# Transformer encoder layer over image tokens with two-dimensional relative position bias

A Trainium2 kernel in raw Bass, and a series of changes to it. Each change is traced through the code, then its result is given.

The kernel computes an encoder layer for 8 images of 30 × 30 tokens: attention with 8 heads and a relative position bias, then an output projection, two layer norms and a GELU feed-forward. `prepare` splits operands into upper and lower `F32R` parts, so that a product is summed from three matmul passes, and it builds the bias table in `dram["skew"]`. `attention` loops over images, heads and 8 tiles: the tensor engine fills `s1` with first scores for the row maxima and `st` with exact scores, while the vector, scalar and gpsimd engines add bias, exponentiate and split. `feed_forward` runs 20 token tiles of 360 with two `res` slots, through `front`, a `body` per tile and a `tail`. Every engine has its own program, and explicit semaphores with `wait_ge` order the sharing inside a block.

## The inputs

The reference program's inputs, by name, type and shape:

~~~text
x: float32 [8, 30, 30, 512]
L0_conv_w_q: float32 [512, 512]
L0_conv_b_q: float32 [512]
L0_conv_w_k: float32 [512, 512]
L0_conv_b_k: float32 [512]
L0_conv_w_v: float32 [512, 512]
L0_conv_b_v: float32 [512]
L0_conv_w_o: float32 [512, 512]
L0_conv_b_o: float32 [512]
L0_conv_dist_bias: float32 [60, 8]
L0_conv_dir_bias: float32 [16, 8]
L0_conv_ln1_g: float32 [512]
L0_conv_ln1_b: float32 [512]
L0_conv_w1: float32 [512, 2048]
L0_conv_b1: float32 [2048]
L0_conv_w2: float32 [2048, 512]
L0_conv_b2: float32 [512]
L0_conv_ln2_g: float32 [512]
L0_conv_ln2_b: float32 [512]
~~~

## The kernel

This version passes the check below. Parts that the changes do not touch are left out, as marked.

~~~python
from contextlib import ExitStack
import concourse.bass as bass
from concourse import mybir
F32 = mybir.dt.float32
F32R = mybir.dt.float32r
I32 = mybir.dt.int32
ALU = mybir.AluOpType
ACT = mybir.ActivationFunctionType
P = 128
IMAGES, GRID, D = 8, 30, 512
S = GRID * GRID
NH = 8
DK = D // NH
FF = 2048
KC = D // P
PAIRS = NH // 2
FC = FF // P
LN_EPS = 1e-5
DISTS, DIRS = 60, 16
ROWS = 4
TILE = ROWS * GRID
TILES = -(-GRID // ROWS)
LAST = S - (TILES - 1) * TILE
SPAD = TILES * TILE
HALF = S // 2
SHIFTS = GRID + ROWS * (TILES - 1) + 2
UROWS, UCOLS = SHIFTS + ROWS - 1, 2 * GRID - 1
WINDOW = SHIFTS * GRID
SCALE = DK ** -0.5
def tile_rows(t):
    return TILE if t < TILES - 1 else LAST
def prepare(nc, dram, x_hi, x_lo, wv, v, k_hi1, q_hi2, ident, spread):
    with ExitStack() as ctx:
        def sb(name, shape, dt=F32):
            return ctx.enter_context(nc.sbuf_tensor(name, shape, dt))
        def sem(name):
            return ctx.enter_context(nc.semaphore(name))
        CH = 413
        NCH = UROWS * UCOLS // CH
# ... lines 40 to 44 left out
        u_ps = ctx.enter_context(nc.psum_tensor("u_ps", [P, 4, 512], F32))
# ... lines 46 to 59 left out
            def _(sp):
                sp.dma_start(table[0:DISTS, :], dram["dist_bias"]).then_inc(table_landed, 16)
                sp.dma_start(table[DISTS:DISTS + DIRS, :], dram["dir_bias"]).then_inc(table_landed, 16)
                sp.dma_start(onehot[:, :], dram["displacement_onehot"]).then_inc(table_landed, 16)
                for i, name in enumerate(("w_q", "w_k")):
                    for k in range(KC):
                        sp.dma_start(qk_split[:, :, i, 1, k].bitcast(F32),
                                     dram[name][k * P:(k + 1) * P, :].rearrange("p (c n) -> p c n", c=PAIRS))\
                          .then_inc(raw_landed[i], 16)
                with sp.Fori(0, KC) as k:
                    sp.dma_start(wv[:, 1, bass.ds(k, 1)].rearrange("p a n -> p (a n)").bitcast(F32),
                                 dram["w_v"][bass.ds(k * P, P), :]).then_inc(raw_landed[2], 16)
                with sp.Fori(0, KC) as k:
                    sp.dma_start(x_lo[:, bass.ds(k, 1)].rearrange("p a n -> p (a n)").bitcast(F32),
                                 dram["x_t"][bass.ds(k * P, P), 0:S]).then_inc(first_x_landed, 16)
                sp.wait_ge(u_copied, NCH)
                for w in range(GRID):
                    sp.dma_start(dram["skew"][:, w].rearrange("h (r c) -> h r c", c=GRID),
                                 u_view[:, :, GRID - 1 - w:2 * GRID - 1 - w]).then_inc(skew_stored, 16)
                sp.wait_ge(skew_stored, 16 * GRID)
            @block.scalar
            def _(act):
                for i in range(2):
                    act.wait_ge(raw_landed[i], 16 * KC)
                    for c in range(PAIRS):
                        nc.scalar.activation(qk_split[:, c, i, 0], qk_split[:, c, i, 1].bitcast(F32),
                                             ACT.Copy).then_inc(w_hi_done, 1)
                act.wait_ge(raw_landed[2], 16 * KC)
                nc.scalar.activation(wv[:, 0], wv[:, 1].bitcast(F32), ACT.Copy).then_inc(w_hi_done, 1)
                act.wait_ge(first_x_landed, 16 * KC)
                for k in range(KC):
                    nc.scalar.activation(x_hi[:, k], x_lo[:, k].bitcast(F32), ACT.Copy).then_inc(x_hi_done, 1)
                act.wait_ge(w_lo_done, 2 * PAIRS)
                act.dma_start(dram["qk_weights"].rearrange("c p n -> p c n"),
                              qk_split[:, :, :, :, :, :].rearrange("p c i s k n -> p c (i s k n)").bitcast(F32)).then_inc(split_stored, 16)
                act.wait_ge(split_stored, 16)
            @block.vector
            def _(dve):
                for j in range(NCH):
                    dve.wait_ge(u_ready, j + 1)
                    nc.vector.tensor_copy(u_sb[:, j * CH:(j + 1) * CH], u_ps[0:NH, j % 4, 0:CH]).then_inc(u_copied, 1)
                n = 0
                for i in range(2):
                    for c in range(PAIRS):
                        n += 1
                        dve.wait_ge(w_hi_done, n)
                        nc.vector.tensor_tensor(qk_split[:, c, i, 1], qk_split[:, c, i, 1].bitcast(F32),
                                                qk_split[:, c, i, 0].bitcast(F32), ALU.subtract).then_inc(w_lo_done, 1)
                dve.wait_ge(w_hi_done, n + 1)
                nc.vector.tensor_tensor(wv[:, 1], wv[:, 1].bitcast(F32), wv[:, 0].bitcast(F32),
                                        ALU.subtract).then_inc(w_lo_done, 1)
                for k in range(KC):
                    dve.wait_ge(x_hi_done, k + 1)
                    nc.vector.tensor_tensor(x_lo[:, k], x_lo[:, k].bitcast(F32), x_hi[:, k].bitcast(F32), ALU.subtract)
            @block.gpsimd
            def _(pool):
                nc.gpsimd.memset(ident[:, :], 0.0).then_inc(constant_step, 1)
                nc.gpsimd.memset(spread[:, :, :], -1.0).then_inc(constant_step, 1)
                pool.wait_ge(constant_step, 2)
                nc.gpsimd.affine_select(out=ident[:, :], in_=ident[:, :], compare_op=ALU.not_equal, fill=1.0,
                                        base=0, pattern=[[-1, TILE]], channel_multiplier=1).then_inc(constant_step, 1)
                flat = spread[:, :, :].rearrange("p a n -> p (a n)")
                nc.gpsimd.affine_select(out=flat, in_=flat, compare_op=ALU.is_ge, fill=0.0, base=0,
                                        pattern=[[1, SPAD]], channel_multiplier=-TILE).then_inc(constant_step, 1)
                pool.wait_ge(constant_step, 4)
                nc.gpsimd.affine_select(out=flat, in_=flat, compare_op=ALU.is_ge, fill=0.0, base=TILE - 1,
                                        pattern=[[-1, SPAD]], channel_multiplier=TILE)
                for t in range(TILES):
                    nc.gpsimd.memset(v[:, t, :, DK:DK + 1], 1.0)
                nc.gpsimd.memset(q_hi2[:, :, S:SPAD].bitcast(F32), 0.0).then_inc(constant_step, 1)
                pool.wait_ge(constant_step, 5)
                nc.gpsimd.memset(k_hi1[DK:DK + TILES, :, :].bitcast(F32), 1.0)
            @block.tensor
            def _(pe):
                pe.wait_ge(table_landed, 48)
                for j in range(NCH):
                    if j >= 4:
                        pe.wait_ge(u_copied, j - 3)
                    nc.tensor.matmul(u_ps[0:NH, j % 4, 0:CH], table[:, :], onehot[:, j * CH:(j + 1) * CH],
                                     start=True, stop=True).then_inc(u_ready, 1)
def attention(nc, dram, images, x_hi, x_lo, wv, v, k_hi1, q_hi2, ident, spread):
    with ExitStack() as ctx:
        def sb(name, shape, dt=F32):
            return ctx.enter_context(nc.sbuf_tensor(name, shape, dt))
        def ps(name):
            return ctx.enter_context(nc.psum_tensor(name, [P, 2, 512], F32))
        def sem(name):
            return ctx.enter_context(nc.semaphore(name))
        STEPS = NH * TILES
        RING = 4
# ... lines 150 to 185 left out
        biased = sem("biased")
        exped = sem("exped")
        pv_done = sem("pv_done")
        ctx_copied = sem("ctx_copied")
        ctx_stored = sem("ctx_stored")
        N = None
        FIRST = [[(N, N, N), (N, 0, N), (1, N, N), (2, N, 3), (4, N, N), (5, N, 6), (7, N, N), (N, N, N)],
                 [(N, N, N), (N, N, N), (N, 0, N), (1, N, N), (2, N, 3), (4, N, 5), (6, N, 7), (N, N, N)]]
        FIRST_V = [[], [], [0, 1], [2, 3], [4, 5], [6, 7], [], []]
        TURN_V = 6
        WEIGHED = [[0, 1, 1, 1, 1, 1, 1, 2], [1, 0, 1, 1, 1, 1, 1, 2]]
        def halves(a):
            return a.rearrange("p (t n) -> p t n", t=2)
        def window(h, rows, top):
            stop = top - S
            return halves(bias[0:rows, h, top:(stop if stop >= 0 else None):-1])
        def projected(h):
            return h // 2 + 1 if h % 2 == 0 and h // 2 + 1 < PAIRS else None
        def each_image(eng, image):
            with eng.Fori(0, images - 1) as b:
                image(b, True)
            image(images - 1, False)
        from_one = [x_split, qk_ready, v_ready, lo_split, max_spread, scores_ready, biased, pv_done, ctx_copied,
                    ctx_stored]
        with nc.Block() as block:
            @block.sync
            def _(sp):
                for counted in from_one:
                    sp.sem_inc(counted, 1)
        with nc.Block() as block:
            @block.sync
            def _(sp):
# ... lines 218 to 224 left out
                for a in range(ROWS):
                    o = (ROWS - 1 - a) * GRID
                    sp.dma_start(bias[a * GRID:(a + 1) * GRID, :, :],
                                 dram["skew"][:, :, o:o + WINDOW].rearrange("h w n -> w h n")).then_inc(bias_landed, 16)
                def image(b, has_next):
                    for c in range(1, PAIRS):
                        sp.wait_ge(qk_ready, b * (2 * PAIRS) + (2 * c + 1))
                        load_pair(c)
                    if has_next:
                        sp.wait_ge(v_ready, b * TILES + (TILES + 1))
                        sp.wait_ge(qk_ready, b * (2 * PAIRS) + (2 * PAIRS + 1))
                        load_pair(0)
                        with sp.Fori(0, KC) as k:
# ... lines 238 to 240 left out
            @block.gpsimd
            def _(pool):
                def lower_qk(b, h):
                    s, j, r = h % 2, h // 2 % 2, DK * (h % 2)
                    pool.wait_ge(hi_copied, b * NH + (h + 1))
                    nc.gpsimd.tensor_tensor(q_lom[0:DK, s, 0:S], q_f[r:r + DK, j], q_hi2[r:r + DK, s, 0:S].bitcast(F32),
                                            ALU.subtract).then_inc(q_lo_done, 1)
                    pool.wait_ge(q_lo_done, b * NH + (h + 1))
                    nc.gpsimd.tensor_tensor(k_hilo[DK:P, s], k_f[r:r + DK, j], k_hilo[r:r + DK, s].bitcast(F32),
                                            ALU.subtract).then_inc(lo_split, 1)
                    pool.wait_ge(lo_split, b * NH + (h + 2))
                def lower_x(b, k):
                    pool.wait_ge(x_upper_done, b * KC + (k + 1))
                    nc.gpsimd.tensor_tensor(x_lo[:, k], x_lo[:, k].bitcast(F32), x_hi[:, k].bitcast(F32),
                                            ALU.subtract).then_inc(x_split, 1)
                    pool.wait_ge(x_split, b * KC + (k + 2))
                def image(b, has_next):
                    lower_qk(b, 0)
                    for h in range(1, NH):
# ... lines 260 to 262 left out
                            lower_x(b, k)
                each_image(pool, image)
            @block.scalar
            def _(act):
                def stage(b, i, c):
                    act.wait_ge(qk_ready, b * (2 * PAIRS) + (2 * c + i + 2))
                    act.wait_ge(lo_split, b * NH + max(2 * c - 1, 1))
                    src = st[0] if c == 0 and i == 1 else s1
                    out = halves(q_f[:, c % 2, S - 1::-1]) if i == 0 else halves(k_f[:, c % 2])
                    nc.scalar.activation(out, src[:, :, 0:HALF], ACT.Identity, bias=b_qk[:, i, c:c + 1],
                                         scale=SCALE if i == 0 else 1.0).then_inc(qk_staged, 1)
                def upper(b, h, part):
                    s, j, r = h % 2, h // 2 % 2, DK * (h % 2)
                    if part == 0:
                        act.wait_ge(qk_staged, b * (2 * PAIRS) + (2 * (h // 2) + 2))
                        act.wait_ge(scores_ready, b * STEPS + (1 + (TILES * (h - 1) if h else 0)))
                        nc.scalar.activation(q_hi2[0:DK, s, 0:S], q_f[r:r + DK, j], ACT.Copy)
                        nc.scalar.activation(k_hilo[0:DK, s], k_f[r:r + DK, j], ACT.Copy).then_inc(head_hi, 1)
                    else:
                        nc.scalar.activation(q_hi2[DK:P, s, 0:S], q_f[r:r + DK, j], ACT.Copy)
                        if r:
                            nc.scalar.activation(k_hilo[DK:P, s], k_f[r:r + DK, j], ACT.Copy)
                        nc.scalar.activation(k_hi1[0:DK, s], k_f[r:r + DK, j], ACT.Copy).then_inc(hi_copied, 1)
# ... lines 286 to 304 left out
                def image(b, has_next):
                    stage(b, 0, 0)
                    stage(b, 1, 0)
                    upper(b, 0, 0)
                    upper(b, 0, 1)
                    for h in range(NH):
                        if h + 1 < NH:
                            upper(b, h + 1, 0)
                        for t in range(TILES):
                            exponentials(b, h, t)
                            if t < 2 and projected(h):
                                stage(b, t, projected(h))
                            if h and t == (0 if projected(h) else 1):
                                take_context(b, h - 1)
                            if t == 2 and h:
                                store_context(b, h - 1)
                            if t == 2 and h + 1 < NH:
                                upper(b, h + 1, 1)
                            if has_next and h == NH - 2 and 3 <= t < 3 + KC:
                                upper_x(b, t - 3)
                    take_context(b, NH - 1)
# ... lines 326 to 329 left out
            def _(dve):
                def take_v(b, t):
                    dve.wait_ge(v_ready, b * TILES + (t + 2))
                    m = tile_rows(t)
                    nc.vector.tensor_tensor(v[0:m, t, :, 0:DK], st[(t // 2 + 1) % 2][0:m, t % 2, :].rearrange("p (h n) -> p h n", n=DK),
                                            bv[0:m, :].rearrange("p (h n) -> p h n", n=DK), ALU.add).then_inc(v_staged, 1)
                def first_max(b, h, t):
                    top = (SHIFTS - ROWS + 1 - ROWS * t) * GRID + GRID - 1
                    for n in range(2):
                        dve.wait_ge(first_ready, b * (2 * STEPS) + (2 * (TILES * h + t) + n + 1))
                        dve.sem_inc(first_seen, 1)
                        nc.vector.tensor_tensor_reduce(s1[0:TILE, n, 0:HALF], s1[0:TILE, n, 0:HALF], window(h, TILE, top)[:, n],
                                                       1.0, -3e38, ALU.add, ALU.max, half_maxima[:, n, t:t + 1]).then_inc(maxed, 1)
                def join_max(b, h):
                    dve.wait_ge(maxed, b * (2 * STEPS) + 2 * TILES * (h + 1))
                    nc.vector.tensor_tensor(maxima[:, :], half_maxima[:, 0], half_maxima[:, 1], ALU.max).then_inc(max_joined, 1)
                def spread_max(b, h):
                    dve.wait_ge(turned, b * NH + (h + 1))
                    a = s1[0:TILES, 0:1, 0:TILE].to_broadcast([TILES, TILES, TILE])
                    nc.vector.tensor_tensor(q_lom[DK:DK + TILES, h % 2, :].rearrange("p (a n) -> p a n", a=TILES),
                                            a, spread[:, :, :], ALU.mult).then_inc(max_spread, 1)
                def add_bias(b, h, t):
                    s, m = TILES * h + t, tile_rows(t)
# ... lines 353 to 356 left out
                    nc.vector.tensor_tensor(halves(probs[0:m, s % RING, :]), st[s % 2][0:m, :, 0:HALF], window(h, m, top),
                                            ALU.add).then_inc(biased, 1)
                dve.wait_ge(small_landed, 48)
                dve.wait_ge(bias_landed, 16 * ROWS)
                def image(b, has_next):
# ... lines 362 to 366 left out
                            spread_max(b, 0)
                        take_v(b, t)
                        if t == TURN_V - 1:
                            join_max(b, 0)
                    for h in range(NH):
                        for t in range(TILES):
                            before, after, between = FIRST[projected(h) is not None][t] if h + 1 < NH else (N, N, N)
                            if t == TILES - 1 and h + 1 < NH:
                                spread_max(b, h + 1)
                            if before is not N:
                                first_max(b, h + 1, before)
                            add_bias(b, h, t)
                            for i in (after, between):
# ... lines 380 to 384 left out
            @block.tensor
            def _(pe):
                def project(b, i, c):
                    out = s1
                    if i == 0:
                        pe.wait_ge(wqk_landed, (b * PAIRS + (c + 1)) * 16)
                        if c == 0:
                            pe.wait_ge(x_split, b * KC + 1)
                        pe.wait_ge(max_spread, b * NH + max(2 * c, 1))
                    elif c == 0:
                        out = st[0]
                        pe.wait_ge(biased, b * STEPS + 1)
                    else:
                        pe.wait_ge(qk_staged, b * (2 * PAIRS) + (2 * c + 1))
                    for k in range(KC):
                        for w, xs in ((0, x_hi), (0, x_lo), (1, x_hi)):
                            for n in range(2):
                                mm = nc.tensor.matmul(out[:, n, 0:HALF], w_qk[:, i, w, k, :],
                                                      xs[:, k, n * HALF:(n + 1) * HALF],
                                                      start=(k == 0 and w == 0 and xs is x_hi),
                                                      stop=(k == KC - 1 and w == 1))
                    mm.then_inc(qk_ready, 1)
                def project_v(b, t, between):
                    m = tile_rows(t)
                    if t == 2:
                        pe.wait_ge(qk_staged, b * (2 * PAIRS) + 2)
                    if t < 4:
                        pe.wait_ge(biased, b * STEPS + 1)
# ... lines 413 to 422 left out
                    for i in between[1:]:
                        first_scores(b, 0, i)
                def first_scores(b, h, t):
                    s = h % 2
                    if t == 0:
                        pe.wait_ge(head_hi, b * NH + (h + 1))
                        pe.wait_ge(qk_staged, b * (2 * PAIRS) + min(2 * ((h + 1) // 2 + 1), 2 * PAIRS))
                        if h:
                            pe.wait_ge(max_spread, b * NH + (h + 1))
                    for n in range(2):
                        if t:
                            pe.wait_ge(maxed, b * (2 * STEPS) + (2 * (TILES * h + t) + n - 1))
                        nc.tensor.matmul(s1[0:TILE, n, 0:HALF], q_hi2[0:DK, s, t * TILE:(t + 1) * TILE],
                                              k_hilo[0:DK, s, n * HALF:(n + 1) * HALF], start=True, stop=True)\
                            .then_inc(first_ready, 1)
# ... lines 438 to 441 left out
                def scores(b, h, t):
                    s, m, i = h % 2, tile_rows(t), TILES * h + t
                    if t == 0:
                        pe.wait_ge(lo_split, b * NH + (h + 2))
                        pe.wait_ge(max_spread, b * NH + (h + 2))
                    if i < 2:
                        pe.wait_ge(v_staged, b * TILES + TILES)
# ... lines 449 to 458 left out
                    mm.then_inc(scores_ready, 1)
                def weigh_values(b, h, t, h_next=None, between=None):
                    m, i = tile_rows(t), TILES * h + t
                    pe.wait_ge(exped, b * STEPS + (i + 1))
# ... lines 463 to 465 left out
                        mm = nc.tensor.matmul(ct[0:DK + 1, n, 0:HALF], v[0:m, t, h], probs[0:m, i % RING, n * HALF:(n + 1) * HALF],
                                              start=(t == 0), stop=(t == TILES - 1))
                        if n == 0 and between is not N:
                            first_scores(b, h_next, between)
                    mm.then_inc(pv_done, 1)
                def image(b, has_next):
                    project(b, 1, 0)
                    for t in range(TILES):
                        if t == TURN_V:
                            turn_max(b, 0)
                        project_v(b, t, FIRST_V[t])
                    late = []
                    for h in range(NH):
                        for t in range(TILES):
                            before, after, between = FIRST[projected(h) is not None][t] if h + 1 < NH else (N, N, N)
                            if t == TILES - 1 and h + 1 < NH:
                                turn_max(b, h + 1)
                            if before is not N:
                                first_scores(b, h + 1, before)
                            scores(b, h, t)
                            late.append((h, t))
                            if t == 0 and projected(h):
                                project(b, 0, projected(h))
                            if after is not N:
                                first_scores(b, h + 1, after)
                            for u in range(WEIGHED[projected(h) is not None][t] if late[1:] else 0):
                                weigh_values(b, *late.pop(0), h + 1, between if not u else N)
                            if t == 1 and projected(h):
                                project(b, 1, projected(h))
                    if has_next:
                        project(b + 1, 0, 0)
                    for at in late:
                        weigh_values(b, *at)
                project(0, 0, 0)
                each_image(pe, image)
TOKENS = IMAGES * S
SUB = 120
SUBS = 3
TT = SUB * SUBS
NT = TOKENS // TT
NEWTON = 3
RSQRT_MAGIC = 0x5F3759DF
def feed_forward(nc, dram):
    with ExitStack() as ctx:
        def sb(name, shape, dt=F32):
            return ctx.enter_context(nc.sbuf_tensor(name, shape, dt))
        def ps(name, shape):
            return ctx.enter_context(nc.psum_tensor(name, shape, F32))
        def sem(name):
            return ctx.enter_context(nc.semaphore(name))
# ... lines 516 to 570 left out
        h_split = sem("h_split")
        y_step = sem("y_step")
        y_taken = sem("y_taken")
        scaled = sem("scaled")
        residual_ready = sem("residual_ready")
        out_ready = sem("out_ready")
        out_stored = [sem("out_stored_even"), sem("out_stored_odd")]
        LN_OPS = SUBS * 2 + 3 + 3 * NEWTON
        CONTEXT_AT, OUT_AT, NORM_AT, TURN_AT = 2, 6, 8, 13
        TURNED = [[]] * TURN_AT + [[0, 1, 2], [3]] + [[]] * (FC - TURN_AT - 2)
        TAKEN = [[]] * TURN_AT + [[0, 1], [2, 3]] + [[]] * (FC - TURN_AT - 2)
        def tiles(eng, front, body, tail):
            front(0, 0, 0)
            body(0, 0, 0, False, True)
            with eng.Fori(0, (NT - 2) // 2) as u:
                body(u * 2 + 1, u, 1, True, True)
                body(u * 2 + 2, u + 1, 0, True, True)
            body(NT - 1, (NT - 1) // 2, 1, True, False)
            tail(NT - 1, 1)
        def nothing(*_):
            return None
        with nc.Block() as block:
            @block.sync
            def _(sp):
                def load_context(t, c):
                    if c == 0:
                        sp.wait_ge(a_split, t * KC)
                    sp.wait_ge(ctx_split, t * KC + (c - 1 if c >= 2 else 0))
                    sp.sem_inc(sp_passed, 1)
                    sp.dma_start(c_raw[:, c % 2], dram["ctx"][c * P:(c + 1) * P, bass.ds(t * TT, TT)])\
                      .then_inc(ctx_landed[c % 2], 16)
                    for i in range(2):
                        sp.dma_start(c_inv[i * DK:(i + 1) * DK, c % 2],
                                     dram["inverse"][2 * c + i:2 * c + i + 1, bass.ds(t * TT, TT)].to_broadcast([DK, TT]))\
                          .then_inc(ctx_landed[c % 2], 16)
                def load_x(t, u, e):
                    sp.wait_ge(out_stored[e], u * 16)
                    sp.dma_start(res[:, e], dram["x"][bass.ds(t * TT, TT), :].rearrange("(s p) n -> p s n", p=SUB))\
                      .then_inc(x_landed[e], 16)
                def load_weights(n):
                    name, to, begin, end = weights[n]
                    with sp.Fori(begin, end) as k:
                        sp.dma_start(to[1][:, bass.ds(k, 1)].rearrange("p a n -> p (a n)").bitcast(F32),
                                     dram[name][bass.ds(k * P, P), :]).then_inc(weights_landed[n], 16)
                def front(t, u, e):
# ... lines 616 to 620 left out
                    for col, name in ((b1_col, "b1"), (g1_col, "ln1_g_col"), (be1_col, "ln1_b_col")):
                        sp.dma_start(col[:, :], dram[name]).then_inc(rows_landed, 16)
                    load_x(t, u, e)
                    sp.wait_ge(inverted, 1)
                    sp.dma_start(dram["inverse"].rearrange("h (a n) -> (h a) n", a=P // NH), sums[:, :])\
                      .then_inc(inverse_stored, 16)
                    load_weights(1)
                    sp.wait_ge(inverse_stored, 16)
                    load_context(t, 0)
                    load_context(t, 1)
                    load_weights(2)
                    load_context(t, 2)
                    load_context(t, 3)
                    for n in range(3, len(weights)):
                        load_weights(n)
                def store(t, e):
                    sp.wait_ge(out_ready, t + 1)
                    sp.dma_start(dram["out"][bass.ds(t * TT, TT), :].rearrange("(s p) n -> p s n", p=SUB), res[:, e])\
                      .then_inc(out_stored[e], 16)
                def body(t, u, e, has_prev, has_next):
                    if has_next:
                        for c in range(KC):
                            load_context(t + 1, c)
                    if has_prev:
                        store(t - 1, 1 - e)
                    if has_next:
                        load_x(t + 1, u + e, 1 - e)
                tiles(sp, front, body, store)
                sp.wait_ge(out_stored[0], NT // 2 * 16)
                sp.wait_ge(out_stored[1], NT // 2 * 16)
            @block.gpsimd
            def _(pool):
                def divide_context(t, e):
                    for c in range(KC):
                        pool.wait_ge(ctx_landed[c % 2], (t * 2 + (c // 2 + 1)) * 48)
                        nc.gpsimd.tensor_tensor(c_raw[:, c % 2], c_raw[:, c % 2], c_inv[:, c % 2], ALU.mult).then_inc(divided, 1)
                        pool.wait_ge(ctx_hi, t * KC + (c + 1))
                        nc.gpsimd.tensor_tensor(parts_t[e][1][:, c], c_raw[:, c % 2], parts_t[e][0][:, c].bitcast(F32),
                                                ALU.subtract).then_inc(ctx_split, 1)
                def bias_x(u, e):
                    pool.wait_ge(x_landed[e], (u + 1) * 16)
                    for s in range(SUBS):
                        nc.gpsimd.tensor_tensor(res[:, e, s], res[:, e, s], bo_row[:, :], ALU.add).then_inc(x_biased, 1)
                def scale_and_shift(n, e, g_row, b_row, done):
                    for s in range(SUBS):
                        nc.gpsimd.tensor_tensor(res[:, e, s], res[:, e, s], g_row[:, :], ALU.mult).then_inc(scaled, 1)
                    pool.wait_ge(scaled, n * SUBS + SUBS)
                    for s in range(SUBS):
                        i = nc.gpsimd.tensor_tensor(res[:, e, s], res[:, e, s], b_row[:, :], ALU.add)
                    i.then_inc(done, 1)
                def body(t, u, e, has_prev, has_next):
                    if has_next:
                        divide_context(t + 1, 1 - e)
                    if has_prev:
                        pool.wait_ge(normed2, t * SUBS)
                        scale_and_shift(t * 2, 1 - e, g2_row, be2_row, out_ready)
                    if has_next:
                        bias_x(u + e, 1 - e)
                        pool.wait_ge(turned, t * KC + 2 * KC)
                        scale_and_shift(t * 2 + 1, 1 - e, g1_row, be1_row, residual_ready)
                def first(t, u, e):
                    nc.gpsimd.memset(ident[:, :], 0.0).then_inc(ident_set, 1)
                    pool.wait_ge(ident_set, 1)
                    nc.gpsimd.affine_select(out=ident[:, :], in_=ident[:, :], compare_op=ALU.not_equal, fill=1.0,
                                            base=0, pattern=[[-1, SUB]], channel_multiplier=1).then_inc(ident_set, 1)
                    pool.wait_ge(rows_landed, 16 * 9)
                    nc.gpsimd.tensor_tensor(be1_row[:, :], be1_row[:, :], b2_row[:, :], ALU.add).then_inc(rows_added, 1)
                    divide_context(t, e)
                    bias_x(u, e)
                    pool.wait_ge(rows_added, 1)
                    pool.wait_ge(turned, KC)
                    scale_and_shift(0, e, g1_row, be1_row, residual_ready)
                def tail(t, e):
                    pool.wait_ge(normed2, NT * SUBS)
                    scale_and_shift(2 * NT - 1, e, g2_row, be2_row, out_ready)
                tiles(pool, first, body, tail)
            @block.scalar
            def _(act):
                def weights_upper(n):
                    _, to, begin, end = weights[n]
                    act.wait_ge(weights_landed[n], (end - begin) * 16)
                    nc.scalar.activation(to[0][:, begin:end], to[1][:, begin:end].bitcast(F32), ACT.Copy).then_inc(weights_hi, 1)
                def context_upper(t, e, c):
                    act.wait_ge(divided, t * KC + (c + 1))
                    nc.scalar.activation(parts_t[e][0][:, c], c_raw[:, c % 2], ACT.Copy).then_inc(ctx_hi, 1)
# ... lines 706 to 715 left out
                def gelu(t, f):
                    act.wait_ge(h_ready, t * FC + (f + 1))
                    act.wait_ge(h_split, t * FC + (f - 1 if f >= 2 else 0))
                    nc.scalar.activation(g[:, f % 2], h_ps[:, f % 2, 0:TT], ACT.Gelu, bias=b1_col[:, f:f + 1])\
                      .then_inc(g_done, 1)
                    act.wait_ge(y_step, t * FC + (f - 1 if f >= 2 else 0))
                    act.wait_ge(g_done, t * FC + (f + 1))
                    nc.scalar.activation(h_t[0][:, f % 2], g[:, f % 2], ACT.Copy).then_inc(h_hi, 1)
                def front(t, u, e):
                    for n in range(2):
                        weights_upper(n)
                    context_upper(t, e, 0)
                    context_upper(t, e, 1)
                    weights_upper(2)
                    context_upper(t, e, 2)
                    context_upper(t, e, 3)
                    for n in range(3, len(weights)):
                        weights_upper(n)
                    act.wait_ge(rows_landed, 16 * 9)
                    for c in range(KC):
                        take_turned(t, e, c)
                def body(t, u, e, has_prev, has_next):
                    for f in range(FC):
                        gelu(t, f)
                        if CONTEXT_AT <= f < CONTEXT_AT + KC and has_next:
                            context_upper(t + 1, 1 - e, f - CONTEXT_AT)
                        for c in TAKEN[f] if has_next else ():
                            take_turned(t + 1, 1 - e, c)
                tiles(act, front, body, nothing)
            @block.vector
            def _(dve):
# ... lines 747 to 749 left out
                def moments(q, e, s):
                    then(nc.vector.bn_stats(stats[:, :], res[:, e, s]), q, 2 * s + 1)
                    dve.sem_inc(ln_passed, 1)
                    then(nc.vector.bn_aggr(mean_var[:, s, :], stats[:, :]), q, 2 * s + 2)
                def inverse_roots(q):
                    n = 2 * SUBS
                    bits = root[:, :].bitcast(I32)
                    then(nc.vector.tensor_scalar(var[:, :], mean_var[:, :, 1], LN_EPS, None, ALU.add), q, n + 1)
                    then(nc.vector.tensor_scalar(bits, var[:, :].bitcast(I32), 1, None, ALU.logical_shift_right), q, n + 2)
                    then(nc.vector.tensor_scalar(bits, bits, -1.0, float(RSQRT_MAGIC), ALU.mult, ALU.add), q, n + 3)
                    n += 3
                    for _ in range(NEWTON):
                        then(nc.vector.tensor_tensor(step[:, :], root[:, :], root[:, :], ALU.mult), q, n + 1)
                        then(nc.vector.scalar_tensor_tensor(out=step[:, :], in0=step[:, :], scalar=-0.5, in1=var[:, :],
                                                            op0=ALU.mult, op1=ALU.mult), q, n + 2)
                        then(nc.vector.scalar_tensor_tensor(out=root[:, :], in0=step[:, :], scalar=1.5, in1=root[:, :],
                                                            op0=ALU.add, op1=ALU.mult), q, n + 3)
                        n += 3
                def normalise(e, done):
                    for s in range(SUBS):
                        nc.vector.tensor_scalar(res[:, e, s], res[:, e, s], mean_var[:, s, 0:1], root[:, s:s + 1],
                                                ALU.subtract, ALU.mult).then_inc(done, 1)
                def take_z(t, e, s):
                    dve.wait_ge(x_biased, t * SUBS + (s + 1))
                    dve.wait_ge(z_ready, t * SUBS + (s + 1))
                    nc.vector.tensor_tensor(res[:, e, s], z_ps[0:SUB, s, :], res[:, e, s], ALU.add).then_inc(z_taken, 1)
                    dve.wait_ge(z_taken, t * SUBS + (s + 1))
                def a_lower(t, e, c):
                    dve.wait_ge(a_hi, t * KC + (c + 1))
                    nc.vector.tensor_tensor(parts_t[e][1][:, c], c_raw[:, c % 2], parts_t[e][0][:, c].bitcast(F32),
                                            ALU.subtract).then_inc(a_split, 1)
# ... lines 781 to 784 left out
                def take_y(t, e):
                    dve.wait_ge(residual_ready, t + 1)
                    dve.wait_ge(y_step, t * FC + FC)
                    for s in range(SUBS):
                        nc.vector.tensor_tensor(res[:, e, s], y_ps[0:SUB, s, :], res[:, e, s], ALU.add).then_inc(y_taken, 1)
                def weights_lower(n):
                    dve.wait_ge(weights_hi, n + 1)
                    _, to, begin, end = weights[n]
                    nc.vector.tensor_tensor(to[1][:, begin:end], to[1][:, begin:end].bitcast(F32),
                                            to[0][:, begin:end].bitcast(F32), ALU.subtract).then_inc(weights_lo, 1)
                def front(t, u, e):
                    dve.wait_ge(sums_landed, 16)
                    nc.vector.reciprocal(sums[:, :], sums[:, :]).then_inc(inverted, 1)
                    for n in range(3):
                        weights_lower(n)
                    for s in range(SUBS):
                        take_z(0, 0, s)
                        moments(0, 0, s)
                        if s < 2:
                            weights_lower(3 + s)
                    inverse_roots(0)
                    normalise(0, normed1)
                    for c in range(KC):
                        a_lower(0, 0, c)
                def body(t, u, e, has_prev, has_next):
                    for f in range(FC):
                        h_lower(t, f)
                        if not has_prev and f in (1, 3):
                            weights_lower(5 + f // 2)
                        if has_prev:
                            if f == 0:
                                dve.wait_ge(y_taken, t * SUBS)
                            if f < SUBS:
                                moments(t * 2, 1 - e, f)
                            if f == SUBS:
# ... lines 820 to 830 left out
                    take_y(t, e)
                def tail(t, e):
                    dve.wait_ge(y_taken, NT * SUBS)
                    for s in range(SUBS):
                        moments(NT * 2 - 1, e, s)
                    inverse_roots(NT * 2 - 1)
                    normalise(e, normed2)
                tiles(dve, front, body, tail)
            @block.tensor
            def _(pe):
                PASSES = ((0, 0), (0, 1), (1, 0))
                def project_out(t, e, s):
                    if s == 0:
                        pe.wait_ge(ctx_split, t * KC + KC)
# ... lines 845 to 859 left out
                def widen(t, e, f):
                    if f == 0:
                        pe.wait_ge(a_split, t * KC + KC)
                    pe.wait_ge(g_done, t * FC + (f - 1 if f >= 2 else 0))
                    for k in range(KC):
                        for x, w in ((0, 0), (1, 0), (0, 1)):
# ... lines 866 to 868 left out
                def narrow(t, f, first_tile):
# ... lines 870 to 878 left out
                    mm.then_inc(y_step, 1)
                def front(t, u, e):
                    pe.wait_ge(weights_lo, 1)
                    for s in range(SUBS):
                        project_out(0, 0, s)
                    pe.wait_ge(ident_set, 2)
                    for c in range(KC):
                        turn(0, 0, c)
                def body(t, u, e, has_prev, has_next):
                    for f in range(FC):
                        if not has_prev and f == 0:
                            pe.wait_ge(weights_lo, 3)
                        widen(t, e, f)
                        for c in TURNED[f] if has_next else ():
                            turn(t + 1, 1 - e, c)
                        if f:
                            narrow(t, f - 1, not has_prev)
                        if OUT_AT <= f < OUT_AT + SUBS and has_next:
                            project_out(t + 1, 1 - e, f - OUT_AT)
                    narrow(t, FC - 1, not has_prev)
                tiles(pe, front, body, nothing)
def build(nc, dram, images=IMAGES):
    with ExitStack() as ctx:
        def sb(name, shape, dt=F32):
            return ctx.enter_context(nc.sbuf_tensor(name, shape, dt))
# ... lines 904 to 928 left out
def kernel(**inputs):
# ... lines 930 to 947 left out
    dram = {name: nc.dram_tensor(name, a.shape, mybir.dt.from_np(a.dtype), kind="ExternalInput").ap()
            for name, a in arrays.items()}
    for name, shape in (("skew", (NH, GRID, UROWS * GRID)), ("qk_weights", (PAIRS, P, 4 * KC * P)),
                        ("ctx", (D, TOKENS)), ("sums", (NH, TOKENS)), ("inverse", (NH, TOKENS))):
        dram[name] = nc.dram_tensor(name, shape, F32, kind="Internal").ap()
    dram["out"] = nc.dram_tensor("out", (TOKENS, D), F32, kind="ExternalOutput").ap()
# ... lines 954 to 957 left out
~~~

## The check

Each version is built for the chip and then run in the instruction-level simulator with its race detector on. The run must end, and the outputs must be finite and agree with the reference within bounds. A version can fail by a data race (a PSUM bank conflict among them), a semaphore race, a deadlock, NaN or inf, wrong values, a read of memory that it has not written, or a refusal by the build. The simulator fills memory that was never written with NaN and refuses most reads of bytes that still belong to an earlier tile.

## Change 1, to the kernel above

~~~diff
--- before.py
+++ after.py
@@ -587,6 +587,13 @@
                 body(u * 2 + 2, u + 1, 0, True, True)
             body(NT - 1, (NT - 1) // 2, 1, True, False)
             tail(NT - 1, 1)
+        def scale_and_shift(eng, ops, n, e, g_row, b_row, done):
+            for s in range(SUBS):
+                ops.tensor_tensor(res[:, e, s], res[:, e, s], g_row[:, :], ALU.mult).then_inc(scaled, 1)
+            eng.wait_ge(scaled, n * SUBS + SUBS)
+            for s in range(SUBS):
+                i = ops.tensor_tensor(res[:, e, s], res[:, e, s], b_row[:, :], ALU.add)
+            i.then_inc(done, 1)
         def nothing(*_):
             return None
         with nc.Block() as block:
@@ -624,14 +631,13 @@
                     sp.wait_ge(inverted, 1)
                     sp.dma_start(dram["inverse"].rearrange("h (a n) -> (h a) n", a=P // NH), sums[:, :])\
                       .then_inc(inverse_stored, 16)
-                    load_weights(1)
                     sp.wait_ge(inverse_stored, 16)
                     load_context(t, 0)
                     load_context(t, 1)
-                    load_weights(2)
+                    load_weights(1)
                     load_context(t, 2)
                     load_context(t, 3)
-                    for n in range(3, len(weights)):
+                    for n in range(2, len(weights)):
                         load_weights(n)
                 def store(t, e):
                     sp.wait_ge(out_ready, t + 1)
@@ -661,23 +667,16 @@
                     pool.wait_ge(x_landed[e], (u + 1) * 16)
                     for s in range(SUBS):
                         nc.gpsimd.tensor_tensor(res[:, e, s], res[:, e, s], bo_row[:, :], ALU.add).then_inc(x_biased, 1)
-                def scale_and_shift(n, e, g_row, b_row, done):
-                    for s in range(SUBS):
-                        nc.gpsimd.tensor_tensor(res[:, e, s], res[:, e, s], g_row[:, :], ALU.mult).then_inc(scaled, 1)
-                    pool.wait_ge(scaled, n * SUBS + SUBS)
-                    for s in range(SUBS):
-                        i = nc.gpsimd.tensor_tensor(res[:, e, s], res[:, e, s], b_row[:, :], ALU.add)
-                    i.then_inc(done, 1)
                 def body(t, u, e, has_prev, has_next):
                     if has_next:
                         divide_context(t + 1, 1 - e)
                     if has_prev:
                         pool.wait_ge(normed2, t * SUBS)
-                        scale_and_shift(t * 2, 1 - e, g2_row, be2_row, out_ready)
+                        scale_and_shift(pool, nc.gpsimd, t * 2, 1 - e, g2_row, be2_row, out_ready)
                     if has_next:
                         bias_x(u + e, 1 - e)
                         pool.wait_ge(turned, t * KC + 2 * KC)
-                        scale_and_shift(t * 2 + 1, 1 - e, g1_row, be1_row, residual_ready)
+                        scale_and_shift(pool, nc.gpsimd, t * 2 + 1, 1 - e, g1_row, be1_row, residual_ready)
                 def first(t, u, e):
                     nc.gpsimd.memset(ident[:, :], 0.0).then_inc(ident_set, 1)
                     pool.wait_ge(ident_set, 1)
@@ -689,11 +688,8 @@
                     bias_x(u, e)
                     pool.wait_ge(rows_added, 1)
                     pool.wait_ge(turned, KC)
-                    scale_and_shift(0, e, g1_row, be1_row, residual_ready)
-                def tail(t, e):
-                    pool.wait_ge(normed2, NT * SUBS)
-                    scale_and_shift(2 * NT - 1, e, g2_row, be2_row, out_ready)
-                tiles(pool, first, body, tail)
+                    scale_and_shift(pool, nc.gpsimd, 0, e, g1_row, be1_row, residual_ready)
+                tiles(pool, first, body, nothing)
             @block.scalar
             def _(act):
                 def weights_upper(n):
@@ -722,14 +718,10 @@
                     act.wait_ge(g_done, t * FC + (f + 1))
                     nc.scalar.activation(h_t[0][:, f % 2], g[:, f % 2], ACT.Copy).then_inc(h_hi, 1)
                 def front(t, u, e):
-                    for n in range(2):
-                        weights_upper(n)
-                    context_upper(t, e, 0)
-                    context_upper(t, e, 1)
-                    weights_upper(2)
-                    context_upper(t, e, 2)
-                    context_upper(t, e, 3)
-                    for n in range(3, len(weights)):
+                    weights_upper(0)
+                    for c in range(KC):
+                        context_upper(t, e, c)
+                    for n in range(1, len(weights)):
                         weights_upper(n)
                     act.wait_ge(rows_landed, 16 * 9)
                     for c in range(KC):
@@ -795,22 +787,22 @@
                 def front(t, u, e):
                     dve.wait_ge(sums_landed, 16)
                     nc.vector.reciprocal(sums[:, :], sums[:, :]).then_inc(inverted, 1)
-                    for n in range(3):
+                    for n in range(2):
                         weights_lower(n)
                     for s in range(SUBS):
                         take_z(0, 0, s)
                         moments(0, 0, s)
-                        if s < 2:
-                            weights_lower(3 + s)
                     inverse_roots(0)
                     normalise(0, normed1)
+                    for n in range(2, 4):
+                        weights_lower(n)
                     for c in range(KC):
                         a_lower(0, 0, c)
                 def body(t, u, e, has_prev, has_next):
                     for f in range(FC):
                         h_lower(t, f)
-                        if not has_prev and f in (1, 3):
-                            weights_lower(5 + f // 2)
+                        if not has_prev and f in (1, 3, 5):
+                            weights_lower(4 + f // 2)
                         if has_prev:
                             if f == 0:
                                 dve.wait_ge(y_taken, t * SUBS)
@@ -835,6 +827,9 @@
                         moments(NT * 2 - 1, e, s)
                     inverse_roots(NT * 2 - 1)
                     normalise(e, normed2)
+                    dve.wait_ge(scaled, (NT * 2 - 1) * SUBS)
+                    dve.wait_ge(normed2, NT * SUBS)
+                    scale_and_shift(dve, nc.vector, NT * 2 - 1, e, g2_row, be2_row, out_ready)
                 tiles(dve, front, body, tail)
             @block.tensor
             def _(pe):
~~~

The last tile's `scale_and_shift` moves from the gpsimd engine to the vector engine, and the opening weight loads, upper copies and `weights_lower` calls are reordered. Two things are to be checked: whether every increment of `out_ready` by either engine is ordered so that each `store` sees its own tile finished, and whether `weights_lo` reaches each count the tensor engine awaits with the right pieces already lowered.

`NT` is 7200 / 360 = 20, and `body` has `has_prev` for t = 1 to 19, so the gpsimd engine raises `out_ready` 19 times. The vector engine's `tail` now raises it once more. `sp.wait_ge(out_ready, t + 1)` makes the store of tile 18 wait for 19.

Before its call the vector engine waits for `normed2` at 60 and `scaled` at 39 × 3 = 117. Count 117 comes with the gpsimd engine's last three multiplies, ahead of its three adds on `res[:, 0]` and the `out_ready` increment behind them. The Trainium skill's architecture page says engines synchronise only through semaphores, and none orders these adds before the vector engine's increment. Eighteen gpsimd increments plus the vector engine's one also make 19, so the sync engine may store tile 18 without its `be2_row` add.

`weights_lower` runs 0, 1, then 2, 3, then 4, 5, 6 at f = 1, 3, 5. The order ascends, so `weights_lo` at n covers pieces 0 to n − 1: at 1 piece 0, at 3 pieces 0 to 2. That place holds; `out_ready` does not.

Verdict: it fails with a semaphore race.

Result: the version failed with a semaphore race.

~~~text
SemaphoreRace: DVE (I-7705) increments semaphore 181:out_ready from 19 to 20 and is not ordered after SP (I-5974)'s wait for it >= 19, which can be met by Pool (I-6213) (incremented it to 19) and also by this update: on hardware the wait may pass after either.
~~~

## Change 2, to the kernel above

This one passes the check and is taken as given; a later change starts from it.

~~~diff
--- before.py
+++ after.py
@@ -574,6 +574,7 @@
         scaled = sem("scaled")
         residual_ready = sem("residual_ready")
         out_ready = sem("out_ready")
+        last_ready = sem("last_ready")
         out_stored = [sem("out_stored_even"), sem("out_stored_odd")]
         LN_OPS = SUBS * 2 + 3 + 3 * NEWTON
         CONTEXT_AT, OUT_AT, NORM_AT, TURN_AT = 2, 6, 8, 13
@@ -587,6 +588,13 @@
                 body(u * 2 + 2, u + 1, 0, True, True)
             body(NT - 1, (NT - 1) // 2, 1, True, False)
             tail(NT - 1, 1)
+        def scale_and_shift(eng, ops, n, e, g_row, b_row, done):
+            for s in range(SUBS):
+                ops.tensor_tensor(res[:, e, s], res[:, e, s], g_row[:, :], ALU.mult).then_inc(scaled, 1)
+            eng.wait_ge(scaled, n * SUBS + SUBS)
+            for s in range(SUBS):
+                i = ops.tensor_tensor(res[:, e, s], res[:, e, s], b_row[:, :], ALU.add)
+            i.then_inc(done, 1)
         def nothing(*_):
             return None
         with nc.Block() as block:
@@ -633,8 +641,8 @@
                     load_context(t, 3)
                     for n in range(3, len(weights)):
                         load_weights(n)
-                def store(t, e):
-                    sp.wait_ge(out_ready, t + 1)
+                def store(t, e, ready, n):
+                    sp.wait_ge(ready, n)
                     sp.dma_start(dram["out"][bass.ds(t * TT, TT), :].rearrange("(s p) n -> p s n", p=SUB), res[:, e])\
                       .then_inc(out_stored[e], 16)
                 def body(t, u, e, has_prev, has_next):
@@ -642,10 +650,12 @@
                         for c in range(KC):
                             load_context(t + 1, c)
                     if has_prev:
-                        store(t - 1, 1 - e)
+                        store(t - 1, 1 - e, out_ready, t)
                     if has_next:
                         load_x(t + 1, u + e, 1 - e)
-                tiles(sp, front, body, store)
+                def tail(t, e):
+                    store(t, e, last_ready, 1)
+                tiles(sp, front, body, tail)
                 sp.wait_ge(out_stored[0], NT // 2 * 16)
                 sp.wait_ge(out_stored[1], NT // 2 * 16)
             @block.gpsimd
@@ -661,23 +671,16 @@
                     pool.wait_ge(x_landed[e], (u + 1) * 16)
                     for s in range(SUBS):
                         nc.gpsimd.tensor_tensor(res[:, e, s], res[:, e, s], bo_row[:, :], ALU.add).then_inc(x_biased, 1)
-                def scale_and_shift(n, e, g_row, b_row, done):
-                    for s in range(SUBS):
-                        nc.gpsimd.tensor_tensor(res[:, e, s], res[:, e, s], g_row[:, :], ALU.mult).then_inc(scaled, 1)
-                    pool.wait_ge(scaled, n * SUBS + SUBS)
-                    for s in range(SUBS):
-                        i = nc.gpsimd.tensor_tensor(res[:, e, s], res[:, e, s], b_row[:, :], ALU.add)
-                    i.then_inc(done, 1)
                 def body(t, u, e, has_prev, has_next):
                     if has_next:
                         divide_context(t + 1, 1 - e)
                     if has_prev:
                         pool.wait_ge(normed2, t * SUBS)
-                        scale_and_shift(t * 2, 1 - e, g2_row, be2_row, out_ready)
+                        scale_and_shift(pool, nc.gpsimd, t * 2, 1 - e, g2_row, be2_row, out_ready)
                     if has_next:
                         bias_x(u + e, 1 - e)
                         pool.wait_ge(turned, t * KC + 2 * KC)
-                        scale_and_shift(t * 2 + 1, 1 - e, g1_row, be1_row, residual_ready)
+                        scale_and_shift(pool, nc.gpsimd, t * 2 + 1, 1 - e, g1_row, be1_row, residual_ready)
                 def first(t, u, e):
                     nc.gpsimd.memset(ident[:, :], 0.0).then_inc(ident_set, 1)
                     pool.wait_ge(ident_set, 1)
@@ -689,11 +692,8 @@
                     bias_x(u, e)
                     pool.wait_ge(rows_added, 1)
                     pool.wait_ge(turned, KC)
-                    scale_and_shift(0, e, g1_row, be1_row, residual_ready)
-                def tail(t, e):
-                    pool.wait_ge(normed2, NT * SUBS)
-                    scale_and_shift(2 * NT - 1, e, g2_row, be2_row, out_ready)
-                tiles(pool, first, body, tail)
+                    scale_and_shift(pool, nc.gpsimd, 0, e, g1_row, be1_row, residual_ready)
+                tiles(pool, first, body, nothing)
             @block.scalar
             def _(act):
                 def weights_upper(n):
@@ -722,14 +722,10 @@
                     act.wait_ge(g_done, t * FC + (f + 1))
                     nc.scalar.activation(h_t[0][:, f % 2], g[:, f % 2], ACT.Copy).then_inc(h_hi, 1)
                 def front(t, u, e):
-                    for n in range(2):
-                        weights_upper(n)
-                    context_upper(t, e, 0)
-                    context_upper(t, e, 1)
-                    weights_upper(2)
-                    context_upper(t, e, 2)
-                    context_upper(t, e, 3)
-                    for n in range(3, len(weights)):
+                    weights_upper(0)
+                    for c in range(KC):
+                        context_upper(t, e, c)
+                    for n in range(1, len(weights)):
                         weights_upper(n)
                     act.wait_ge(rows_landed, 16 * 9)
                     for c in range(KC):
@@ -800,17 +796,17 @@
                     for s in range(SUBS):
                         take_z(0, 0, s)
                         moments(0, 0, s)
-                        if s < 2:
-                            weights_lower(3 + s)
                     inverse_roots(0)
                     normalise(0, normed1)
+                    for n in range(3, 4):
+                        weights_lower(n)
                     for c in range(KC):
                         a_lower(0, 0, c)
                 def body(t, u, e, has_prev, has_next):
                     for f in range(FC):
                         h_lower(t, f)
-                        if not has_prev and f in (1, 3):
-                            weights_lower(5 + f // 2)
+                        if not has_prev and f in (1, 3, 5):
+                            weights_lower(4 + f // 2)
                         if has_prev:
                             if f == 0:
                                 dve.wait_ge(y_taken, t * SUBS)
@@ -835,6 +831,9 @@
                         moments(NT * 2 - 1, e, s)
                     inverse_roots(NT * 2 - 1)
                     normalise(e, normed2)
+                    dve.wait_ge(scaled, (NT * 2 - 1) * SUBS)
+                    dve.wait_ge(normed2, NT * SUBS)
+                    scale_and_shift(dve, nc.vector, NT * 2 - 1, e, g2_row, be2_row, last_ready)
                 tiles(dve, front, body, tail)
             @block.tensor
             def _(pe):
~~~

## Change 3, to the kernel above

~~~diff
--- before.py
+++ after.py
@@ -189,18 +189,21 @@
         ctx_copied = sem("ctx_copied")
         ctx_stored = sem("ctx_stored")
         N = None
-        FIRST = [[(N, N, N), (N, 0, N), (1, N, N), (2, N, 3), (4, N, N), (5, N, 6), (7, N, N), (N, N, N)],
+        FIRST = [[(N, N, N), (N, N, N), (N, 0, N), (1, N, 2), (3, N, N), (4, N, 5), (6, N, 7), (N, N, N)],
                  [(N, N, N), (N, N, N), (N, 0, N), (1, N, N), (2, N, 3), (4, N, 5), (6, N, 7), (N, N, N)]]
         FIRST_V = [[], [], [0, 1], [2, 3], [4, 5], [6, 7], [], []]
         TURN_V = 6
-        WEIGHED = [[0, 1, 1, 1, 1, 1, 1, 2], [1, 0, 1, 1, 1, 1, 1, 2]]
+        TAKE_AT = 1
+        PV_LAG = 2
+        ENDING = 2
         def halves(a):
             return a.rearrange("p (t n) -> p t n", t=2)
         def window(h, rows, top):
             stop = top - S
             return halves(bias[0:rows, h, top:(stop if stop >= 0 else None):-1])
         def projected(h):
-            return h // 2 + 1 if h % 2 == 0 and h // 2 + 1 < PAIRS else None
+            c = h // 2 + 1
+            return (h % 2, c) if c < PAIRS else None
         def each_image(eng, image):
             with eng.Fori(0, images - 1) as b:
                 image(b, True)
@@ -266,7 +269,7 @@
             def _(act):
                 def stage(b, i, c):
                     act.wait_ge(qk_ready, b * (2 * PAIRS) + (2 * c + i + 2))
-                    act.wait_ge(lo_split, b * NH + max(2 * c - 1, 1))
+                    act.wait_ge(lo_split, b * NH + (2 * c + 1 if i else max(2 * c - 1, 1)))
                     src = st[0] if c == 0 and i == 1 else s1
                     out = halves(q_f[:, c % 2, S - 1::-1]) if i == 0 else halves(k_f[:, c % 2])
                     nc.scalar.activation(out, src[:, :, 0:HALF], ACT.Identity, bias=b_qk[:, i, c:c + 1],
@@ -308,15 +311,17 @@
                     upper(b, 0, 0)
                     upper(b, 0, 1)
                     for h in range(NH):
-                        if h + 1 < NH:
+                        if h % 2 == 0:
                             upper(b, h + 1, 0)
                         for t in range(TILES):
                             exponentials(b, h, t)
-                            if t < 2 and projected(h):
-                                stage(b, t, projected(h))
-                            if h and t == (0 if projected(h) else 1):
+                            if t == TAKE_AT and h:
                                 take_context(b, h - 1)
-                            if t == 2 and h:
+                            if t == 1 and projected(h):
+                                stage(b, *projected(h))
+                            if t == 1 and h % 2 and h + 1 < NH:
+                                upper(b, h + 1, 0)
+                            if t == TAKE_AT + 1 and h:
                                 store_context(b, h - 1)
                             if t == 2 and h + 1 < NH:
                                 upper(b, h + 1, 1)
@@ -370,7 +375,7 @@
                             join_max(b, 0)
                     for h in range(NH):
                         for t in range(TILES):
-                            before, after, between = FIRST[projected(h) is not None][t] if h + 1 < NH else (N, N, N)
+                            before, after, between = FIRST[h % 2][t] if h + 1 < NH else (N, N, N)
                             if t == TILES - 1 and h + 1 < NH:
                                 spread_max(b, h + 1)
                             if before is not N:
@@ -388,14 +393,12 @@
                     out = s1
                     if i == 0:
                         pe.wait_ge(wqk_landed, (b * PAIRS + (c + 1)) * 16)
-                        if c == 0:
-                            pe.wait_ge(x_split, b * KC + 1)
                         pe.wait_ge(max_spread, b * NH + max(2 * c, 1))
                     elif c == 0:
                         out = st[0]
                         pe.wait_ge(biased, b * STEPS + 1)
                     else:
-                        pe.wait_ge(qk_staged, b * (2 * PAIRS) + (2 * c + 1))
+                        pe.wait_ge(max_spread, b * NH + (2 * c + 1))
                     for k in range(KC):
                         for w, xs in ((0, x_hi), (0, x_lo), (1, x_hi)):
                             for n in range(2):
@@ -426,7 +429,7 @@
                     s = h % 2
                     if t == 0:
                         pe.wait_ge(head_hi, b * NH + (h + 1))
-                        pe.wait_ge(qk_staged, b * (2 * PAIRS) + min(2 * ((h + 1) // 2 + 1), 2 * PAIRS))
+                        pe.wait_ge(qk_staged, b * (2 * PAIRS) + min(h + 2, 2 * PAIRS))
                         if h:
                             pe.wait_ge(max_spread, b * NH + (h + 1))
                     for n in range(2):
@@ -469,6 +472,8 @@
                             first_scores(b, h_next, between)
                     mm.then_inc(pv_done, 1)
                 def image(b, has_next):
+                    pe.wait_ge(x_split, b * KC + 1)
+                    project(b, 0, 0)
                     project(b, 1, 0)
                     for t in range(TILES):
                         if t == TURN_V:
@@ -477,26 +482,21 @@
                     late = []
                     for h in range(NH):
                         for t in range(TILES):
-                            before, after, between = FIRST[projected(h) is not None][t] if h + 1 < NH else (N, N, N)
+                            before, after, between = FIRST[h % 2][t] if h + 1 < NH else (N, N, N)
                             if t == TILES - 1 and h + 1 < NH:
                                 turn_max(b, h + 1)
                             if before is not N:
                                 first_scores(b, h + 1, before)
                             scores(b, h, t)
                             late.append((h, t))
-                            if t == 0 and projected(h):
-                                project(b, 0, projected(h))
+                            if t == 1 and projected(h):
+                                project(b, *projected(h))
                             if after is not N:
                                 first_scores(b, h + 1, after)
-                            for u in range(WEIGHED[projected(h) is not None][t] if late[1:] else 0):
+                            for u in range(ENDING if t == TILES - 1 else 1 if len(late) > PV_LAG else 0):
                                 weigh_values(b, *late.pop(0), h + 1, between if not u else N)
-                            if t == 1 and projected(h):
-                                project(b, 1, projected(h))
-                    if has_next:
-                        project(b + 1, 0, 0)
                     for at in late:
                         weigh_values(b, *at)
-                project(0, 0, 0)
                 each_image(pe, image)
 TOKENS = IMAGES * S
 SUB = 120
~~~

Query and key projections of a pair are spread over two heads, each image's first projection moves to its start, and a fixed lag replaces `WEIGHED`. Two things are to be checked: whether every write of `s1` by `project` and `first_scores` follows the last read of its previous contents, and whether `weigh_values` runs wherever `FIRST` names a `between` tile and `take_context` awaits `pv_done`.

`s1` is read by `stage`, `first_max` and `spread_max`. `max_spread` starts at 1 and gains 8 an image, so `project(b, 0, 0)`, awaiting b·8 + 1, follows every earlier spread. In head h at t = 1, both branches of `project` await b·8 + h + 2, which means heads 0 to h are spread. Tile 0 of head h + 1 comes at t = 2 and awaits `qk_staged` at b·8 + `min(h + 3, 8)`. Two stages precede head 0 and heads 0 to 5 add one each, so that count includes head h's stage. Later tiles await `maxed` for the same half of the tile before. Head 0's tile 0 awaits `qk_staged` at b·8 + 2, both opening stages. Every write by these two follows its reader.

With `PV_LAG = 2` and `ENDING = 2`, head h weighs nothing at t = 0, (h − 1, 7) at t = 1 (nothing in head 0), (h, t − 2) at t = 2 to 6, and (h, 5), (h, 6) at t = 7. `FIRST` names `between` only at t = 3, 5, 6 or 4, 5, 6, where one call runs. `take_context(b, h - 1)` stands at t = 1, where the tensor engine issues (h − 1, 7), whose `exped` wait names the last of head h − 1's exponentials; (7, 7) follows the loop.

Verdict: it passes the check.

Result: the version passed the check.

## Change 4, on top of change 2

~~~diff
--- before.py
+++ after.py
@@ -722,10 +722,14 @@
                     act.wait_ge(g_done, t * FC + (f + 1))
                     nc.scalar.activation(h_t[0][:, f % 2], g[:, f % 2], ACT.Copy).then_inc(h_hi, 1)
                 def front(t, u, e):
-                    weights_upper(0)
-                    for c in range(KC):
-                        context_upper(t, e, c)
-                    for n in range(1, len(weights)):
+                    for n in range(2):
+                        weights_upper(n)
+                    context_upper(t, e, 0)
+                    context_upper(t, e, 1)
+                    weights_upper(2)
+                    context_upper(t, e, 2)
+                    context_upper(t, e, 3)
+                    for n in range(3, len(weights)):
                         weights_upper(n)
                     act.wait_ge(rows_landed, 16 * 9)
                     for c in range(KC):
~~~

The scalar engine's `front` again interleaves `weights_upper` with `context_upper`, taking two weight pieces first, while the other engines keep their order. Two things are to be checked: whether the scalar engine's waits on `weights_landed` and `divided` can all be met in the order in which the sync engine issues its loads, and whether each `weights_hi` count still names the piece that `weights_lower` reads.

The scalar engine's first wait is piece 0, as in the version it starts from. Piece 1 comes next, and the sync engine issues `load_weights(1)` before `sp.wait_ge(inverse_stored, 16)`, having waited, in the printed lines of its `front`, for `out_stored` at 0 and for `inverted`, raised by a reciprocal that precedes every `weights_lower`. Contexts 0 and 1 then need `a_split` and `ctx_split` at 0, and `load_weights(2)` has no wait. Contexts 2 and 3 need `ctx_split` at 1 and 2. Those counts come from gpsimd after `ctx_hi` 1 and 2, which `context_upper` 0 and 1 raise once `divided` is 1 and 2. The scalar engine reaches both with only pieces 0 and 1 landed, so no wait points back to a load not yet issued. Piece 2 is issued before context 2, and pieces 3 onward after context 3, in the same order on both engines.

`weights_upper` still runs 0, 1, 2, 3 and upward, each call adding one to `weights_hi`. `dve.wait_ge(weights_hi, n + 1)` therefore means piece n's upper copy is complete, so `weights_lower(n)` reads a written `to[0]` and overwrites `to[1]` only after the copy has read it.

Verdict: it passes the check.

Result: the version passed the check.
